# A change to a kernel

A Trainium2 kernel in raw Bass. Each change is traced through the code before it is run; then its result is given, and at the end why.

## The inputs

The reference program's inputs, by name, type and shape:

~~~text
L0_attn_x: float32 [2, 1024, 128]
L0_attn_qkv_w: float32 [384, 128]
L0_attn_qkv_b: float32 [384]
L0_attn_out_w: float32 [128, 128]
L0_attn_out_b: float32 [128]
L0_ffn_ln1_weight: float32 [128]
L0_ffn_ln1_bias: float32 [128]
L0_ffn_ln2_weight: float32 [128]
L0_ffn_ln2_bias: float32 [128]
L0_ffn_qkv_weight: float32 [256, 128]
L0_ffn_proj_weight: float32 [128, 128]
L0_ffn_router_weight: float32 [128, 8]
L0_ffn_moe_w1: float32 [8, 128, 512]
L0_ffn_moe_w2: float32 [8, 512, 128]
~~~

## The kernel

This version passes the check below. Parts that the changes do not touch are left out, as marked.

~~~python
from contextlib import ExitStack
import concourse.bass as bass
from concourse import mybir
F32 = mybir.dt.float32
BF16 = mybir.dt.bfloat16
U32 = mybir.dt.uint32
ALU = mybir.AluOpType
ACT = mybir.ActivationFunctionType
AX = mybir.AxisListType
P = 128
S = 2
N = 1024
D = 128
H = 16
DH = D // H
NB = N // P
NT = S * NB
HALF = N // 2
QUARTER = N // 4
RING = 3
WIDE_RING = 7
TURN_COLS = 32
GROUP = 4
KEPT = 2 * GROUP
SCALE = float(DH) ** -0.5
PARTS = 3
PRODUCTS = PARTS * PARTS * DH
ROW_ALIBI = PRODUCTS
ROW_MAX = ROW_ALIBI + 3 * NB
K_MAX = ROW_MAX
K_EXP = ROW_MAX + PARTS
SLOTS = 4
SAVED = (48, 16, 16, 48)
FIRST = 3
PIECE_BANK = (6, 0, 1, 5, 1, 2, 7, 0)
V_BANK = (2, 7, 6, 0)
TURN_BANK = (4, 5, 3, 4)
W_BANK, LATE_BANK, LAST_BANK = 3, 1, 2
TC = 4
UNITS_C = H // 2
UNITS = NT // TC * UNITS_C
PAIRS_C = UNITS_C // 2
PAIRS = UNITS // 2
HALVES = 2 * UNITS
SPANS = ((0, 4), (4, 4), (8, 4), (12, 2), (14, 2))
BANDS = len(SPANS)
LAST = BANDS - 1
PER_S = 2
FOURS = 24
SMALL = 3
EXPERTS = 8
TOP = 2
CAP = 640
CT = CAP // P
F = 512
FT = F // P
KV = 8
QKV = 256
EPS = 1e-5
LAST_BANKS = (6, 7, 2, 3, 4)
XW = D + 2
TO = D
WEIGHT = D + 1
SMALL_DMAS = 9
WEIGHT_DMAS = 4
FILLS = EXPERTS + TOP * NT // 8
SCATTERS = 2
LAST_GROUPS = ((0, 2), (2, 4), (4, 8), (8, 12), (12, 14), (14, 16))
(RECIP_A, RECIP_B, TURN, PROJECT, HID, STATS0, ROOT0, X1, L1, T1, QKV_MM, SCORE, EXP2, MIX, ATT_T, PROJECT2, HID2,
 STATS2, ROOT2, X2, T2, LOGITS, LESS_MAX, EXP_LOGITS, ROUTE_A, ROUTE_B, RANK, SLOT, SCATTER0, SCATTER1, SCATTER2,
 SCATTER3) = range(32)
STAGES = SCATTER3 + 1
ENTRIES = (PROJECT, T1, QKV_MM, ATT_T, PROJECT2, T2, LOGITS, RANK)
FIRST_AT = {RECIP_A: 3, RECIP_B: 4, TURN: 5, PROJECT: 6, HID: 6, STATS0: 6, ROOT0: 7, X1: 7, L1: 9, T1: 10, QKV_MM: 11,
            SCORE: 11, EXP2: 11, MIX: 11, ATT_T: 11, PROJECT2: 12, HID2: 12, STATS2: 12, ROOT2: 13, X2: 13, T2: 15,
            LOGITS: 16, LESS_MAX: 16, EXP_LOGITS: 17, ROUTE_A: 17, ROUTE_B: 18, RANK: 19, SLOT: 19, SCATTER0: 20,
            SCATTER1: 21, SCATTER2: 22, SCATTER3: 23}
AT = (
    FIRST_AT,
    FIRST_AT,
    {RECIP_A: 3, RECIP_B: 4, TURN: 5, PROJECT: 6, HID: 6, STATS0: 6, ROOT0: 7, X1: 7, L1: 9, T1: 10, QKV_MM: 11,
     SCORE: 11.5, EXP2: 12.25, MIX: 12.5, ATT_T: 13.5, PROJECT2: 14, HID2: 14, STATS2: 14.25, ROOT2: 14.25, X2: 14.5,
     T2: 15.5},
    {RECIP_A: 3, TURN: 3, PROJECT: 4.5, HID: 4.75, STATS0: 4.75, ROOT0: 4.75, X1: 5.25, L1: 6, T1: 6.75, QKV_MM: 7,
     SCORE: 7.25, EXP2: 7.5, MIX: 7.75},
)
TAIL_FIRST = ((LOGITS, 2), (ATT_T, 3))
TAIL = TAIL_FIRST + ((LESS_MAX, 2), (EXP_LOGITS, 2), (PROJECT2, 3), (ROUTE_A, 2), (HID2, 3), (STATS2, 3), (ROOT2, 3),
# ... lines 89 to 95 left out
def units_of(c):
    return UNITS_C * SPANS[c][1] // TC
def first_unit(c):
    return sum(units_of(k) for k in range(c))
def entries(stage, c):
    return SPANS[c][1] // 2 if stage == QKV_MM else 1
def hooks(half, places=range(4)):
    for place in places:
        for c in range(LAST):
            at = half + place / 4 - 2 * first_unit(c + 1)
            for stage in range(STAGES):
                if AT[c].get(stage, HALVES) == at:
                    yield stage, c
# ... lines 109 to 129 left out
EXP_PLACE, LATE_PLACE, WIDE = ring_places()
def ring_of(n):
    return n % RING if n < WIDE else (n - WIDE + RING) % WIDE_RING
def heads_in(m):
    return 4 if m >= FOURS else 2
def head_of(m, e):
    n = heads_in(m)
    u = m % (H // n)
    return 2 * n * (u // 2) + 2 * e + u % 2
def first_block(m):
    return NB // 2 + NB // 4 * ((m - FOURS) // SLOTS) if m >= FOURS else NB // 2 * (m // UNITS_C % 2)
def blocks_in(m):
    return NB // heads_in(m)
TABLES = 2
def loads_of(m):
    if m < FOURS:
        return 5 - 4 * (m == 0) + (m % UNITS_C < SLOTS)
    return (10, 10, 9, 9, 5, 5, 5, 5)[m - FOURS]
def loads_by(m):
    return sum(loads_of(k) for k in range(m % SLOTS, m + 1, SLOTS))
def body(nc, t):
    with ExitStack() as ctx:
        def sb(name, shape, dt=F32):
            return ctx.enter_context(nc.sbuf_tensor(name, shape, dt))
        def sem(name):
            return ctx.enter_context(nc.semaphore(name))
        ps = ctx.enter_context(nc.psum_tensor("ps", [P, 8, 512], F32))
# ... lines 157 to 162 left out
        before, ones = sb("before", [P, P], BF16), sb("ones", [P, P], BF16)
# ... lines 164 to 176 left out
        k_stacks = sb("k_stacks", [K_EXP, SLOTS, 2, N], BF16)
        slope_eye = sb("slope_eye", [P, H, P], BF16)
        v_unit = sb("v_unit", [P, SLOTS, NB, 4, 32])
        distance = sb("distance", [P, P], BF16)
        row_max, max_rest = sb("row_max", [P, 2, NB]), sb("max_rest", [P, 2, NB])
        max_parts, max_turned = sb("max_parts", [P, 2, TURN_COLS], BF16), sb("max_turned", [P, 2, TURN_COLS], BF16)
# ... lines 183 to 212 left out
        hot = [hots[:, k, :].rearrange("p (a e) -> p a e", e=EXPERTS) for k in range(TOP)]
        hot_any = sb("hot_any", [P, NT, EXPERTS], BF16)
        rank, slot_of, fits = (sb(n, [P, TC * EXPERTS]) for n in ("rank", "slot_of", "fits"))
        picked, slot_f = sb("picked", [P, TOP, TC * EXPERTS]), sb("slot_f", [P, TOP, TC])
        slot_u = [sb(f"slot_u{c}", [P, TOP, w], U32) for c, (_, w) in enumerate(SPANS)]
        minus_half, eps_column, root_of_eps = sb("minus_half", [P, TC]), sb("eps_column", [P, 1]), sb("root_of_eps", [P, 1])
        flat = probs[:].rearrange("p a n -> p (a n)")
        act_t = [flat[:, u * FT * CAP:(u + 1) * FT * CAP].rearrange("p (f n) -> p f n", f=FT) for u in range(2)]
        first_x = 2 * FT * CAP
        x_in = [flat[:, first_x + u * CT * XW:first_x + (u + 1) * CT * XW].rearrange("p (a w) -> p a w", a=CT)
                for u in range(2)]
        first_x_t = first_x + 2 * CT * XW
        x_in_t = [flat[:, first_x_t + u * CAP:first_x_t + (u + 1) * CAP] for u in range(2)]
        y_out = [prod_mix[:, u].rearrange("p b t d -> p (b t d)")[:, 0:CAP].rearrange("p (a d) -> p a d", a=CT)
                 for u in range(2)]
        columns = [sb(f"columns{u}", [P, CT, 2]) for u in range(2)]
        y_to = [sb(f"y_to{u}", [P, CT], U32) for u in range(2)]
        ld_w, ld_bias, ld_const, ld_slopes = sem("ld_w"), sem("ld_bias"), sem("ld_const"), sem("ld_slopes")
        ld_x = [sem(f"ld_x{g}") for g in range(NT // 4)]
        w_turned, w_kept = sem("w_turned"), sem("w_kept")
        x_turned, x_kept = sem("x_turned"), [sem(f"x_kept{g}") for g in range(NT // 4)]
        ld_columns, bq_ready, b_added = sem("ld_columns"), sem("bq_ready"), sem("b_added")
        qk_ready, qf_ready, q1_ready, r1_ready, q2_ready, q3_ready = (
            sem("qk_ready"), sem("qf_ready"), sem("q1_ready"), sem("r1_ready"), sem("q2_ready"), sem("q3_ready"))
        rest_left, rest_middle, rest_low = sem("rest_left"), sem("rest_middle"), sem("rest_low")
        rest_saved, first_loaded = sem("rest_saved"), sem("first_loaded")
        loaded_direct = sem("loaded_direct")
        parts_saved = [sem(f"parts_saved{b}") for b in range(4)]
        v_ready, v_kept, v_zeros, v_ones = sem("v_ready"), sem("v_kept"), sem("v_zeros"), sem("v_ones")
        loaded = [sem(f"loaded{k}") for k in range(SLOTS)]
        max_loaded = [sem(f"max_loaded{k}") for k in range(SLOTS)]
        max_saved = [sem(f"max_saved{b}") for b in range(2)]
        v_copied = sem("v_copied")
        mx_full, mx_used = sem("mx_full"), sem("mx_used")
        split, max_split, max_swapped = sem("split"), sem("max_split"), sem("max_swapped")
        ring_full, ring_read, pv_done, o_kept = sem("ring_full"), sem("ring_read"), sem("pv_done"), sem("o_kept")
        out_sent, heads_loaded = [sem(f"out_sent{b}") for b in range(2)], sem("heads_loaded")
# ... lines 250 to 278 left out
        E_ = EXPERTS
        block = ctx.enter_context(nc.Block())
        def width(c):
            return SPANS[c][1]
        def tiles(c):
            return range(SPANS[c][0], SPANS[c][0] + width(c))
        def chunk(c):
            return slice(SPANS[c][0], SPANS[c][0] + width(c))
        def rows_of(a, c):
            return a[:, chunk(c), :].rearrange("p a d -> p (a d)")
        def inverses_by(c):
            return sum(width(k) // 2 for k in range(c + 1))
        def keys(m, e):
            if m < FOURS:
                return k_stacks[:, m % SLOTS, e, :]
            k = 4 * (m % SLOTS) + e
            return k_late[:, k, :] if k < H // 2 else k_stacks[:, (k - H // 2) // 2, k % 2, :]
        def queries(m, e):
            n = N // heads_in(m)
            return q_stacks[:, m % SLOTS, n * e:n * (e + 1)]
        def max_pair(k):
            first_bank = RING + 2 * (k % 2)
            return ps[:, first_bank:first_bank + 2, :]
        ps_o = ps[:, 7, 0:QUARTER]
        def turn_of(m):
            return m // SLOTS + 1
        def piece(y):
            s, k = y // 4, y % 4
            return s, (0, 1, 1, 0)[k], (0, 0, 1, 1)[k]
        def late_piece(y):
            return proj[:, 1, :] if y == FIRST else proj_rest[:, y - FIRST - 1, :]
        def first_copies(y, e):
            c, half = piece(y)[1:]
            rows = slice(DH * head_of(0, e), DH * head_of(0, e) + DH)
            for i in range(PARTS):
                to = slice(PARTS * DH * i, PARTS * DH * (i + 1))
                if c == 0:
                    yield (q_stacks[to, 0, HALF * e:HALF * (e + 1)],
                           parts[rows, y, i, :].unsqueeze(1).broadcast_to([DH, PARTS, HALF]))
                else:
                    yield k_stacks[to, 0, e, HALF * half:HALF * (half + 1)], parts[rows, y, :, :]
        def fetch_group(eng, g):
            lo, hi = LAST_GROUPS[g]
            eng.dma_start(got[:, lo:hi, :], yt.rearrange("(a p k) d -> p a (k d)", p=P, k=TOP)[:, lo:hi, :]
                          ).then_inc(fetched[g], 16)
        def shared(g):
            return LAST_GROUPS[g][1] - LAST_GROUPS[g][0] < TC and g > 1
        def each_expert(eng, body):
            body(0, 0)
            with eng.Fori(0, (E_ - 4) // 2) as turn:
                for u in (1, 2):
                    body(turn * 2 + u, u % 2)
            for e in range(E_ - 3, E_):
                body(e, e % 2)
        def has(e, ahead):
            return not isinstance(e, int) or e + ahead < E_
        @block.sync
        def _(sp):
# ... lines 337 to 347 left out
            def first_stack(y):
                sp.wait_ge(q3_ready, y + 1)
                for out, src in first_copies(y, 1):
                    sp.dma_start(out, src).then_inc(loaded_direct, 16)
            def stack_of_four(m, rows):
                k = m % SLOTS
                if k < 2:
                    return k_late[rows, 4 * k:4 * (k + 1), :]
                return k_stacks[rows, 2 * (k - 2):2 * (k - 1), :, :].rearrange("r k e n -> r (k e) n")
            def load_tables(m):
                slot, n, h = m % SLOTS, heads_in(m), head_of(m, 0)
                if m < FOURS:
                    sp.dma_start(k_stacks[ROW_ALIBI:ROW_MAX, slot, :, :],
                                 t["c_alibi_k"][h:h + 3:2].rearrange("e r n -> r e n")).then_inc(loaded[slot], 16)
                elif m < FOURS + SLOTS:
                    sp.dma_start(stack_of_four(m, slice(ROW_ALIBI, ROW_MAX)),
                                 t["c_alibi_k"][h:h + 7:2].rearrange("e r n -> r e n")).then_inc(loaded[slot], 16)
                    if m < FOURS + 2:
                        sp.dma_start(stack_of_four(m, slice(ROW_MAX, K_EXP)),
                                     t["c_minus"].unsqueeze(1).broadcast_to([PARTS, 4, N])).then_inc(loaded[slot], 16)
                if m >= FOURS or m % UNITS_C < SLOTS:
                    first = P * first_block(m)
                    sp.dma_start(q_stacks[ROW_ALIBI:ROW_MAX, slot, :].rearrange("r (e n) -> r e n", e=n),
                                 t["c_alibi_q"][:, first:first + N // n].unsqueeze(1).broadcast_to(
                                     [ROW_MAX - ROW_ALIBI, n, N // n])).then_inc(loaded[slot], 16)
            def load_parts(m):
                slot, s, n = m % SLOTS, m // (2 * UNITS_C), heads_in(m)
                first = P * first_block(m)
                for e in range(n):
                    sp.dma_start(queries(m, e)[0:PRODUCTS],
                                 q_dram[s, head_of(m, e), :, :, first:first + N // n].rearrange(
                                     "p d n -> (p d) n").unsqueeze(1).broadcast_to([PARTS * DH, PARTS, N // n])
                                 ).then_inc(loaded[slot], 16)
                    if n == 2:
                        sp.dma_start(k_stacks[0:PRODUCTS, slot, e, :],
                                     k_dram[s, head_of(m, e)].rearrange("d p n -> (d p) n").unsqueeze(0).broadcast_to(
                                         [PARTS, PARTS * DH, N])).then_inc(loaded[slot], 16)
                if FOURS <= m < FOURS + SLOTS:
                    h = head_of(m, 0)
                    for i in range(PARTS):
                        sp.dma_start(stack_of_four(m, slice(PARTS * DH * i, PARTS * DH * (i + 1))),
                                     k_dram[s, h:h + 7:2].rearrange("e d p n -> (d p) e n")).then_inc(loaded[slot], 16)
            def load_max(m):
                b = m % 2
                sp.wait_ge(max_swapped, m + 1)
                sp.dma_start(max_dram[b], max_turned[:, b, :]).then_inc(max_saved[b], 16)
                sp.wait_ge(max_saved[b], 16 * (m // 2) + 16)
                sp.dma_start(q_stacks[ROW_MAX:K_EXP, m % SLOTS, :].rearrange("a (i b r) -> a i b r", i=NB, b=4),
                             max_dram[b].rearrange("(b a i) r -> a i b r", b=4, a=4)[0:PARTS]
                             ).then_inc(max_loaded[m % SLOTS], 16)
            def send_out(p):
                sp.wait_ge(o_kept, p + 1)
                sp.dma_start(out_dram[p].rearrange("r a n -> a r n"), out_t[:, p % 2, :]).then_inc(out_sent[p % 2], 16)
            def load_heads(c, first, last):
                p0, n = first_unit(c) // 2, units_of(c) // 2
                for p in range(max(p0 + last - 2, 0), p0 + last):
                    sp.wait_ge(out_sent[p % 2], 16 * (p // 2 + 1))
                rows = slice(P // n * first, P // n * last)
                if c < SMALL:
                    sp.dma_start(heads[rows, c % 2].rearrange("p q k n -> p (q k n)"),
                                 out_dram[p0 + first:p0 + last].rearrange(
                                     "p r (e a) n -> (p r e) (a n)", e=2)).then_inc(heads_loaded, 16)
                else:
                    sp.dma_start(heads[rows, c % 2, 0].rearrange("p k n -> p (k n)"),
                                 out_dram[p0 + first:p0 + last].rearrange(
                                     "p r (e a) n -> (p r e) (a n)", e=4)).then_inc(heads_loaded, 16)
            for m in range(3):
                load_tables(m)
            for y in range(3):
                first_stack(y)
            for b in range(3):
                sp.wait_ge(parts_saved[b], SAVED[b])
            load_parts(1)
            load_parts(2)
            load_max(0)
            for m in range(UNITS):
                for c in range(LAST):
                    if m == first_unit(c + 1) + 1:
                        load_heads(c, 0, units_of(c) // 2)
                if m + 3 < UNITS:
                    if m > 0:
                        sp.wait_ge(ring_full, EXP_PLACE[m - 1, NB - 1, 1] + 1)
                    if m + 3 == UNITS_C:
                        sp.wait_ge(parts_saved[3], SAVED[3])
                    if m + 3 == 2 * UNITS_C:
                        sp.wait_ge(rest_saved, 16 * sum(1 if piece(y)[1] else PARTS for y in range(4, 8)))
                    load_tables(m + 3)
                    load_parts(m + 3)
                if m + 1 < UNITS:
                    load_max(m + 1)
                if m % 2 == 0 and m >= 2:
                    send_out(m // 2 - 1)
# ... lines 440 to 442 left out
            def load_w(e, u):
                one = bass.ds(e, 1)
                sp.dma_start(w1[u][:], t["w1"][one].rearrange("o h f -> (o h) f")).then_inc(w_loaded[u], 16)
                sp.dma_start(w2[u][:], t["w2"][one].rearrange("o (a p) h -> p (o a) h", p=P)).then_inc(w_loaded[u], 16)
            def load_x(e, u):
                sp.dma_start(x_in[u], xd.rearrange("(e a p) w -> e p a w", a=CT, p=P)[bass.ds(e, 1)]
                             .rearrange("o p a w -> (o p) a w")).then_inc(x_loaded[u], 16)
# ... lines 450 to 452 left out
            def body(e, u):
                if has(e, 2):
                    sp.wait_ge(e_kept, e + 1)
                    load_x(e + 2, u)
                    sp.wait_ge(y_full, e + 1)
                    load_w(e + 2, u)
# ... lines 459 to 471 left out
        def _(pool):
            pool.dma_start(distance[:], t["c_distance"]).then_inc(ld_const, 16)
            pool.dma_start(slope_eye[:, 0:4, :], t["c_slope_eye"][0:4].rearrange("h p n -> p h n")).then_inc(ld_const, 16)
            pool.dma_start(k_stacks[ROW_MAX:K_EXP, :, :, :].rearrange("r k e n -> r (k e) n"),
                           t["c_minus"].unsqueeze(1).broadcast_to([PARTS, 2 * SLOTS, N])).then_inc(ld_const, 16)
# ... lines 477 to 497 left out
            def split_rest(y):
                s, c, half = piece(y)
                k, b = y - FIRST, y % 4
                cols = slice(half * 512, (half + 1) * 512)
                pool.wait_ge(q1_ready, y + 1)
                if k == 0:
                    pool.wait_ge(q3_ready, FIRST)
                pool.tensor_tensor(rest[:, y % 2, :], late_piece(y), parts[:, b, 0, :],
                                   ALU.subtract).then_inc(rest_left, 1)
                pool.wait_ge(rest_left, k + 1)
                pool.tensor_copy(parts[:, b, 1, :], rest[:, y % 2, :]).then_inc(rest_middle, 1)
                pool.wait_ge(rest_middle, k + 1)
                pool.tensor_tensor(parts[:, b, 2, :], rest[:, y % 2, :], parts[:, b, 1, :],
                                   ALU.subtract).then_inc(rest_low, 1)
                pool.wait_ge(rest_low, k + 1)
                saved = parts_saved[b] if y == FIRST else rest_saved
                if c == 0:
                    for i in range(PARTS):
                        pool.dma_start(q_dram[s, :, i, :, cols], parts[:, b, i, :]).then_inc(saved, 16)
                else:
                    pool.dma_start(k_dram[s, :, :, :, cols].rearrange("h d p n -> (h d) p n"),
                                   parts[:, b, :, :]).then_inc(saved, 16)
            def copy_v(m):
                slot, r, first, n = m % SLOTS, m % 2, m // (2 * UNITS_C) * H + head_of(m, 0), heads_in(m)
                pool.tensor_copy(v_unit[:, slot, :, 0:n, DH * r:DH * (r + 1)],
                                 v_all[:, first:first + 2 * n - 1:2, :, :].rearrange("p e j d -> p j e d")
                                 ).then_inc(v_copied, 1)
            def split_max(m):
                b = m % 2
                src, rst, out = row_max[:, b, :], max_rest[:, b, :], max_parts[:, b, :]
                pool.wait_ge(mx_used, NB * m + NB)
                if m >= 2:
                    pool.wait_ge(max_swapped, m - 1)
                pool.tensor_tensor(out[:, 0:NB], src, no_bits[:], ALU.add).then_inc(split, 1)
                pool.wait_ge(split, 3 * m + 1)
                pool.tensor_tensor(rst, src, out[:, 0:NB], ALU.subtract).then_inc(split, 1)
                pool.wait_ge(split, 3 * m + 2)
                pool.tensor_tensor(out[:, NB:2 * NB], rst, no_bits[:], ALU.add).then_inc(split, 1)
                pool.wait_ge(split, 3 * m + 3)
                pool.tensor_tensor(out[:, 2 * NB:3 * NB], rst, out[:, NB:2 * NB], ALU.subtract).then_inc(max_split, 1)
# ... lines 538 to 589 left out
            def inverse_root(i, src, c):
                pool.wait_ge(var_ready[src], c + 1)
                if c == 0:
                    pool.wait_ge(half_set, 2)
                pool.tensor_scalar(var_eps[i][:, chunk(c)], mv[src][:, chunk(c), 1], EPS, None,
                                   ALU.add).then_inc(var_raised[i], 1)
                pool.wait_ge(var_raised[i], c + 1)
                pool.tensor_tensor(rstd[i][:, chunk(c)], var_eps[i][:, chunk(c)], minus_half[:, 0:width(c)],
                                   ALU.pow).then_inc(rstd_ready[i], 1)
            def root_of_normed(c):
                mine = (slice(None), chunk(c))
                for k in range(2):
                    pool.wait_ge(rstd_ready[0] if k == 0 else unit_var, c + 1)
                    pool.tensor_tensor(normed_var[mine], mv[0][:, chunk(c), 1] if k == 0 else normed_var[mine],
                                       rstd[0][mine], ALU.mult).then_inc(unit_var if k == 0 else normed_var_ready, 1)
                pool.wait_ge(normed_var_ready, c + 1)
                pool.tensor_scalar(var_eps[1][mine], normed_var[mine], EPS, None, ALU.add).then_inc(var_raised[1], 1)
                pool.wait_ge(var_raised[1], c + 1)
                pool.tensor_tensor(rstd[1][mine], var_eps[1][mine], minus_half[:, 0:width(c)], ALU.pow).then_inc(rstd_ready[1], 1)
# ... lines 609 to 649 left out
                if SCATTER0 <= stage <= SCATTER3:
                    if stage == SCATTER0:
                        if c == 0:
                            pool.wait_ge(filled, 16 * FILLS)
                        pool.wait_ge(rows_ready, TOP + c + 1)
                        pool.wait_ge(slots_ready, c + 1)
                    first = (stage - SCATTER0) * SCATTERS
                    for i in range(first, first + SCATTERS):
                        k, j = i // width(c), i % width(c)
                        pool.indirect_dma_start(
                            out=xd, out_offset=bass.IndirectOffsetOnAxis(ap=slot_u[c][:, k, j:j + 1], axis=0),
                            in_=row_of[k][:, tiles(c)[j], :], in_offset=None, bounds_check=E_ * CAP - 1,
                            oob_is_err=False).then_inc(scattered, 16)
            pool.wait_ge(v_kept, 2)
            copy_v(0)
            copy_v(1)
            copy_v(2)
            split_rest(3)
            pool.dma_start(slope_eye[:, 4:H, :], t["c_slope_eye"][4:H].rearrange("h p n -> p h n")).then_inc(ld_slopes, 16)
            split_max(0)
            split_rest(4)
            split_max(1)
            for m in range(UNITS):
                for stage, c in hooks(2 * m):
                    late(stage, c)
                if m + 3 < FOURS + SLOTS:
                    if m > 0:
                        pool.wait_ge(pv_done, NB * m)
                    copy_v(m + 3)
                fetch(m)
                for stage, c in hooks(2 * m + 1):
                    late(stage, c)
                if m + 2 < UNITS:
                    split_max(m + 2)
            for stage, c in TAIL:
                late(stage, c)
            def body(e, u):
                for a in range(CT):
                    if e == E_ - 1:
                        pool.wait_ge(tile_kept, a + 1)
                    elif a == 0:
                        pool.wait_ge(y_kept, e + 1)
                    pool.indirect_dma_start(
                        out=yt, out_offset=bass.IndirectOffsetOnAxis(ap=y_to[u][:, a:a + 1], axis=0),
                        in_=y_out[u][:, a, :], in_offset=None, bounds_check=TOP * NT * P - 1,
                        oob_is_err=False).then_inc(y_sent[u], 16)
# ... lines 696 to 698 left out
        def _(pe):
            def turn_tokens(g):
                pe.wait_ge(ld_x[g], 16)
                for j in range(4):
                    mm = pe.transpose(ps[:, TURN_BANK[g], j * P:(j + 1) * P], x_tok[:, 4 * g + j, :], ident[:])
                mm.then_inc(x_turned, 1)
            def project(y):
                s, c, half = piece(y)
                g = s * 2 + half
                pe.matmul(ps[:, PIECE_BANK[y], :], w_t[:, c, :], x_t[:, g * 512:(g + 1) * 512],
                          start=True, stop=True).then_inc(qk_ready, 1)
            def project_v(g):
                for j in range(4):
                    tile = 4 * g + j
                    mm = pe.matmul(ps[:, V_BANK[g], j * P:(j + 1) * P], x_t[:, tile * P:(tile + 1) * P], w_t[:, 2, :],
                                   start=True, stop=True)
                mm.then_inc(v_ready, 1)
            pe.wait_ge(ld_w, 32)
# ... lines 717 to 755 left out
            def scores(out, lhs, rhs, m, e, at):
                mm = pe.matmul(out, lhs, rhs, start=True, stop=at is None)
                if at is not None:
                    mm = pe.matmul(out[:, at:at + P], slope_eye[:, head_of(m, e), :], distance[:], start=False, stop=True)
                return mm
            def max_half(m, i, h):
                k, e = NB * m + i, i // blocks_in(m)
                blk = first_block(m) + i % blocks_in(m)
                if h == 0 and k >= 2:
                    pe.wait_ge(mx_used, k - 1)
                mm = scores(max_pair(k)[:, h, :], q_stacks[0:K_MAX, m % SLOTS, P * i:P * (i + 1)],
                            keys(m, e)[0:K_MAX, HALF * h:HALF * (h + 1)], m, e, P * (blk % 4) if blk // 4 == h else None)
                if h == 1:
                    mm.then_inc(mx_full, 1)
            def ring_bank(n):
                if RING <= n < WIDE:
                    pe.wait_ge(ring_read, n - RING + 1)
                elif n == WIDE:
                    pe.wait_ge(mx_used, NB * UNITS)
                elif n >= WIDE + WIDE_RING - RING:
                    pe.wait_ge(ring_read, max(WIDE, n - WIDE_RING + 1))
                return ps[:, ring_of(n), :]
            def exp_half(m, j, e):
                n, per = N // heads_in(m), heads_in(m) // 2
                out, at = ring_bank(EXP_PLACE[m, j, e]), P * (j - first_block(m))
                for i in range(per):
                    mm = scores(out[:, n * i:n * (i + 1)], keys(m, per * e + i)[0:K_EXP, P * j:P * (j + 1)],
                                queries(m, per * e + i)[0:K_EXP], m, per * e + i, at if 0 <= at < n else None)
                mm.then_inc(ring_full, 1)
            def values(m, group, half):
                for j in range(GROUP * group, GROUP * (group + 1)):
                    if j % GROUP == 2:
                        for stage, c in (hooks(half, (3,)) if half < HALVES else TAIL_FIRST):
                            late(stage, c)
                    if j == 0:
# ... lines 791 to 800 left out
            def late(stage, c):
# ... lines 802 to 804 left out
                if stage == PROJECT:
                    pe.wait_ge(heads_kept, c + 1)
                    out = ring_bank(n)
                    for j in range(w):
                        mm = pe.matmul(out[:, j * P:(j + 1) * P], turned[:, b, j * P:(j + 1) * P],
                                       wo_t[:] if c < SMALL else wo_last[:], start=True, stop=True)
                if stage == T1:
                    pe.wait_ge(l1_ready, c + 1)
# ... lines 813 to 815 left out
                if stage == QKV_MM:
                    pe.wait_ge(ring_read, LATE_PLACE[T1, c] + 1)
                    for j in range(w):
                        if j % 2 == 0:
                            out = ring_bank(n + j // 2)
                        mm = pe.matmul(out[:, (j % 2) * QKV:(j % 2 + 1) * QKV], turned[:, b, j * P:(j + 1) * P],
                                       wq_t[:], start=True, stop=True)
                        if j % 2 == 1 and j < w - 1:
                            mm.then_inc(ring_full, 1)
                if stage == ATT_T:
                    if c < PER_S:
                        mm = pe.matmul(ring_bank(n), wv_t[:], turned[:, b, :], start=True, stop=True)
                    else:
                        pe.wait_ge(att_ready, c - PER_S + 1)
                        out = ring_bank(n)
                        for j in range(w):
                            mm = pe.transpose(out[:, j * P:(j + 1) * P], l1[:, b, j, :], ident[:])
                if stage == PROJECT2:
                    pe.wait_ge(ring_read, LATE_PLACE[ATT_T, c] + 1)
                    out = ring_bank(n)
                    for j in range(w):
                        mm = pe.matmul(out[:, j * P:(j + 1) * P], turned[:, b, j * P:(j + 1) * P], wp_t[:],
                                       start=True, stop=True)
                if stage == T2:
                    pe.wait_ge(x2_ready, c + 1)
# ... lines 841 to 843 left out
                if stage == LOGITS:
                    if c == 0:
                        pe.wait_ge(small_loaded, 16 * SMALL_DMAS)
                    pe.wait_ge(ring_read, LATE_PLACE[T2, c] + 1)
                    out = ring_bank(n)
                    for j in range(w):
                        mm = pe.matmul(out[:, j * EXPERTS:(j + 1) * EXPERTS], turned[:, b, j * P:(j + 1) * P],
                                       router[:], start=True, stop=True)
                if stage == RANK:
                    pe.wait_ge(hot_ready, c + 1)
                    out = ring_bank(n)[:, 0:w * EXPERTS]
                    pe.matmul(out, before[:], hot_any[:, chunk(c), :].rearrange("p a e -> p (a e)"),
                              start=True, stop=False)
                    end = tiles(c)[-1]
                    for a in range(end):
                        lo = max(a + 1 - tiles(c)[0], 0)
                        mm = pe.matmul(out[:, lo * EXPERTS:], ones[:],
                                       hot_any[:, a, :].unsqueeze(1).broadcast_to([P, w - lo, EXPERTS]),
                                       start=False, stop=(a == end - 1))
                mm.then_inc(ring_full, 1)
            pe.wait_ge(ld_const, 16 * 3)
            pe.wait_ge(x_kept[3], 1)
            pe.wait_ge(first_loaded, 16 * 3 * PARTS)
            pe.wait_ge(loaded[0], 16 * TABLES)
            for m in range(2):
                if m == 1:
                    pe.wait_ge(loaded[1], 16 * loads_by(1))
                for i in range(NB):
                    if m == 0 and i == 1:
                        pe.wait_ge(qf_ready, 4)
                        pe.wait_ge(v_kept, 3)
                    if m == 0 and i == GROUP:
                        pe.wait_ge(loaded_direct, 16 * 3 * PARTS)
                    for h in range(2):
                        max_half(m, i, h)
                    first_work(NB * m + i)
            pe.wait_ge(ld_slopes, 16)
            pe.wait_ge(late_kept, 6)
            pe.wait_ge(qf_ready, 8)
            for m in range(UNITS):
                for group in range(2):
                    half = 2 * m + group
                    for j in range(GROUP * group, GROUP * (group + 1)):
                        if j % 2 == 0:
                            for stage, c in hooks(half, (j % GROUP // 2,)):
                                late(stage, c)
                        if j == 0:
                            pe.wait_ge(max_loaded[m % SLOTS], 16 * turn_of(m))
                            if m + 2 < UNITS:
                                pe.wait_ge(loaded[(m + 2) % SLOTS], 16 * loads_by(m + 2))
                        if m + 2 < UNITS:
                            for h in range(2):
                                max_half(m + 2, j, h)
                        for e in range(2):
                            exp_half(m, j, e)
                    for stage, c in hooks(half, (2,)):
                        late(stage, c)
                    if group == 1:
                        values(m, 0, half)
                    elif m > 0:
                        values(m - 1, 1, half)
            values(UNITS - 1, 1, HALVES)
            for stage, c in TAIL[len(TAIL_FIRST):]:
                late(stage, c)
            def turn_x(e, u):
                pe.wait_ge(x_loaded[u], (e // 2 + 1) * 16 if isinstance(e, int) else (e - u) * 8 + 16)
                if not (isinstance(e, int) and e < 1):
                    pe.wait_ge(e_kept, e)
                for a in range(CT):
                    mm = pe.transpose(ps[:, a // 4, (a % 4) * P:(a % 4 + 1) * P], x_in[u][:, a, 0:D], ident[:])
                mm.then_inc(e_turned, 1)
            def up(e, u):
                pe.wait_ge(e_kept, e + 1)
                if not (isinstance(e, int) and e < 2):
                    pe.wait_ge(w_loaded[u], e // 2 * 32 if isinstance(e, int) else (e - u) * 16)
                for f in range(FT):
                    if not (isinstance(e, int) and e == 0 and f < 2):
                        pe.wait_ge(h_kept, e * FT + (f - 1))
                    for h in range(2):
                        mm = pe.matmul(ps[:, 2 + 2 * (f % 2) + h, 0:CAP // 2], w1[u][:, f * P:(f + 1) * P],
                                       x_in_t[u][:, h * CAP // 2:(h + 1) * CAP // 2], start=True, stop=True)
                    mm.then_inc(h_full, 1)
            def down(e, u):
                if not (isinstance(e, int) and e < 1):
                    pe.wait_ge(y_kept, e)
                for f in range(FT):
                    pe.wait_ge(h_kept, e * FT + (f + 1))
                    for a in range(CT):
                        mm = pe.matmul(ps[:, 6 + a // 4, (a % 4) * P:(a % 4 + 1) * P],
                                       act_t[u][:, f, a * P:(a + 1) * P], w2[u][:, f, :],
                                       start=(f == 0 and a % 4 == 0), stop=(f == FT - 1 and a in (3, CT - 1)))
                mm.then_inc(y_full, 1)
# ... lines 936 to 939 left out
            def down_last(e, u):
                pe.wait_ge(h_kept, e * FT + FT)
                pe.wait_ge(y_kept, e)
                for a in range(CT):
                    for f in range(FT):
                        mm = pe.matmul(ps[:, LAST_BANKS[a], 0:P], act_t[u][:, f, a * P:(a + 1) * P], w2[u][:, f, :],
                                       start=(f == 0), stop=(f == FT - 1))
                    mm.then_inc(tile_full, 1)
            def body(e, u):
                if has(e, 1):
                    turn_x(e + 1, 1 - u)
                if isinstance(e, int) and e == E_ - 1:
                    down_last(e, u)
                    return
                down(e, u)
                if has(e, 1):
                    up(e + 1, 1 - u)
            each_expert(pe, body)
        @block.scalar
        def _(act):
# ... lines 960 to 963 left out
            def project(y):
                c, b = piece(y)[1], y % 2
                out = late_piece(y) if y >= FIRST else proj[:, b, :]
                act.wait_ge(qk_ready, y + 1)
                if y in (2, 3):
                    act.wait_ge(r1_ready, y - 1)
                act.activation(out, ps[:, PIECE_BANK[y], :], ACT.Identity,
                               bias=(bias_q_scaled[:, 0:1] if c == 0 else bias_qk[:, 1:2]),
                               scale=(SCALE if c == 0 else 1.0)).then_inc(qf_ready, 1)
                act.wait_ge(qf_ready, y + 1)
                if y >= 4:
                    act.wait_ge(parts_saved[y % 4], SAVED[y % 4])
                act.copy(parts[:, y % 4, 0, :], out).then_inc(q1_ready, 1)
            def save(y):
                s, c, half = piece(y)
                cols = slice(half * 512, (half + 1) * 512)
                if c == 0:
                    for b, ready in enumerate((q1_ready, q2_ready, q3_ready)):
                        act.wait_ge(ready, y + 1)
                        act.dma_start(q_dram[s, :, b, :, cols], parts[:, y % 4, b, :]).then_inc(parts_saved[y % 4], 16)
                else:
                    act.wait_ge(q3_ready, y + 1)
                    act.dma_start(k_dram[s, :, :, :, cols].rearrange("h d p n -> (h d) p n"),
                                 parts[:, y % 4, :, :]).then_inc(parts_saved[y % 4], 16)
            def second_part(y):
                act.wait_ge(r1_ready, y + 1)
                act.copy(parts[:, y % 4, 1, :], rest[:, y % 2, :]).then_inc(q2_ready, 1)
# ... lines 991 to 1018 left out
            def exponent(m, j, e):
                n, k = EXP_PLACE[m, j, e], NB * m + j
                act.wait_ge(ring_full, n + 1)
                if e == 0 and k >= KEPT:
                    act.wait_ge(pv_done, k - KEPT + 1)
                act.activation(probs[:, k % KEPT, HALF * e:HALF * (e + 1)], ps[:, ring_of(n), :],
                               ACT.Exp).then_inc(ring_read, 1)
            def keep_out(p):
                act.wait_ge(pv_done, NB * (2 * p + 2))
                if p >= 2:
                    act.wait_ge(out_sent[p % 2], 16 * (p // 2))
                act.copy(out_t[:, p % 2, :], ps_o).then_inc(o_kept, 1)
# ... lines 1031 to 1087 left out
            def body(e, u):
                for f in range(FT):
                    act.wait_ge(h_full, e * FT + (f + 1))
                    if not (isinstance(e, int) and e < 2) and f == 0:
                        act.wait_ge(y_full, e - 1)
                    act.activation(act_t[u][:, f, :].rearrange("p (h n) -> p h n", h=2),
                                   ps[:, 2 + 2 * (f % 2):4 + 2 * (f % 2), 0:CAP // 2],
                                   ACT.Gelu).then_inc(h_kept, 1)
# ... lines 1096 to 1119 left out
        def _(dve):
# ... lines 1121 to 1125 left out
            def keep_turned(g):
                dve.wait_ge(x_turned, g + 1)
                dve.tensor_copy(x_t[:, g * 512:(g + 1) * 512], ps[:, TURN_BANK[g], :]).then_inc(x_kept[g], 1)
# ... lines 1129 to 1131 left out
            def third_part(y):
                dve.wait_ge(q2_ready, y + 1)
                dve.wait_ge(r1_ready, y + 1)
                dve.tensor_tensor(parts[:, y % 4, 2, :], rest[:, y % 2, :], parts[:, y % 4, 1, :],
                                  ALU.subtract).then_inc(q3_ready, 1)
            def second_left(y):
                dve.wait_ge(q1_ready, y + 1)
                if y >= 2:
                    dve.wait_ge(q3_ready, y - 1)
                dve.tensor_tensor(rest[:, y % 2, :], proj[:, y % 2, :], parts[:, y % 4, 0, :],
                                  ALU.subtract).then_inc(r1_ready, 1)
            def keep_v(g):
                s, blk = g // 2, 4 * (g % 2)
                dve.wait_ge(v_ready, g + 1)
                for a in range(4):
                    last = dve.tensor_tensor(
                        v_all[:, s * H:(s + 1) * H, blk + a, :],
                        ps[:, V_BANK[g], a * P:(a + 1) * P].rearrange("p (h d) -> p h d", h=H),
                        bias_all[:, :, 2, :], ALU.add)
                last.then_inc(v_kept, 1)
# ... lines 1152 to 1159 left out
            def reduce_row(m, i):
                k = NB * m + i
                dve.wait_ge(mx_full, k + 1)
                dve.tensor_reduce(row_max[:, m % 2, i:i + 1], max_pair(k).rearrange("p a n -> p (a n)"),
                                  AX.X, ALU.max).then_inc(mx_used, 1)
            def swap_max(m):
                b = m % 2
                dve.wait_ge(max_split, m + 1)
                if m >= 2:
                    dve.wait_ge(max_saved[b], 16 * (m // 2))
                dve.transpose(max_turned[:, b, :], max_parts[:, b, :]).then_inc(max_swapped, 1)
            n = [0]
            def done(ins):
                n[0] += 1
                ins.then_inc(chain, 1)
                dve.wait_ge(chain, n[0])
            def norm_stats(i, src, c):
                for j in range(width(c)):
                    last = dve.bn_stats(stats[:, i, j, :], src[:, j, :])
                done(last)
                for j, a in enumerate(tiles(c)):
                    last = dve.bn_aggr(mv[i][:, a, :], stats[:, i, j, :])
                last.then_inc(var_ready[i], 1)
            def head_cols(c, pos, lo):
                first = tiles(c)[0] - NB * (1 - pos)
                return qkv[:, first:first + width(c), :].rearrange("p b (g c) -> p b g c", g=KV)[:, :, :, lo:lo + DH]
            def query_head(a, pos, r):
                return a[:, :, pos, :].rearrange("p b (g r d) -> p b r g d", g=KV, r=2)[:, :, r]
            def top_one(k, left, w):
                bc = lambda a: a[:, 0:w].unsqueeze(2).broadcast_to([P, w, EXPERTS])
                order = expert_rank[:].rearrange("p (a e) -> p a e", e=EXPERTS)[:, 0:w]
                done(dve.tensor_reduce(top[k][:, 0:w], left[:, 0:w], AX.X, ALU.max))
                done(dve.tensor_tensor(cand[:, 0:w], left[:, 0:w], bc(top[k]), ALU.is_equal))
                done(dve.tensor_tensor(cand[:, 0:w], cand[:, 0:w], order, ALU.mult))
                done(dve.tensor_reduce(best[:, 0:w], cand[:, 0:w], AX.X, ALU.max))
                done(dve.tensor_tensor(hot[k][:, 0:w], order, bc(best), ALU.is_equal))
# ... lines 1196 to 1283 left out
                        dve.tensor_tensor(row_of[k][:, chunk(c), WEIGHT], top[k][:, 0:w], top_sum[:, 0:w], ALU.mult)
                if stage == SLOT:
                    we = w * EXPERTS
                    dve.wait_ge(ring_read, LATE_PLACE[RANK, c] + 1)
                    done(dve.tensor_tensor(slot_of[:, 0:we], rank[:, 0:we], expert_base[:, 0:we], ALU.add))
                    done(dve.scalar_tensor_tensor(out=fits[:, 0:we], in0=rank[:, 0:we], scalar=float(CAP),
                                                  in1=slot_of[:, 0:we], op0=ALU.is_lt, op1=ALU.mult))
                    done(dve.tensor_tensor(picked[:, :, 0:we], hots[:, :, 0:we], fits[:, 0:we].unsqueeze(1).broadcast_to(
                        [P, TOP, we]), ALU.mult))
                    done(dve.tensor_reduce(slot_f[:, :, 0:w], picked[:, :, 0:we].rearrange(
                        "p k (a e) -> p k a e", e=EXPERTS), AX.X, ALU.add))
                    dve.tensor_scalar(slot_u[c][:], slot_f[:, :, 0:w], float(EXPERTS * CAP), None,
                                      ALU.add).then_inc(slots_ready, 1)
                    dve.wait_ge(slots_ready, c + 1)
            for m in range(-2, UNITS):
                for i in range(NB):
                    if m + 2 < UNITS:
                        reduce_row(m + 2, i)
                    if i == 2 and 0 <= m + 1 < UNITS:
                        swap_max(m + 1)
                    if i % GROUP == GROUP - 1 and m >= 0:
                        for stage, c in hooks(2 * m + i // GROUP):
                            late(stage, c)
            for stage, c in TAIL:
                late(stage, c)
            def keep_x(e, u):
                dve.wait_ge(e_turned, e + 1)
                if not (isinstance(e, int) and e < 2):
                    dve.wait_ge(h_full, e * FT - FT)
                    dve.wait_ge(y_kept, e - 1)
                dve.tensor_copy(columns[u][:], x_in[u][:, :, TO:XW])
                dve.tensor_scalar(x_in_t[u], ps[:, 0:2, :].rearrange("p a n -> p (a n)")[:, 0:CAP],
                                  ln[:, 2:3], ln[:, 3:4], ALU.mult, ALU.add).then_inc(e_kept, 1)
            def keep_y(e, u):
                dve.wait_ge(y_full, e + 1)
                if not (isinstance(e, int) and e < 2):
                    dve.wait_ge(y_sent[u], (e - u) * (16 * CT // 2))
                dve.wait_ge(e_kept, e + 1)
                dve.tensor_copy(y_to[u][:], columns[u][:, :, 0])
                for a in range(CT):
                    last = dve.tensor_scalar(y_out[u][:, a, :], ps[:, 6 + a // 4, (a % 4) * P:(a % 4 + 1) * P],
                                             columns[u][:, a, 1:2], None, ALU.mult)
                last.then_inc(y_kept, 1)
# ... lines 1327 to 1371 left out
def constants():
    import numpy as np
    def bf16_bits(a):
        return (np.asarray(a, np.float32).view(np.uint32) >> 16).astype(np.uint16)
# ... lines 1376 to 1383 left out
    eye = np.eye(P)
    distance = -np.abs(np.arange(P)[:, None] - np.arange(P)[None, :])
    rows, cols = np.arange(P)[:, None], np.arange(P)[None, :]
    experts_ = np.arange(EXPERTS)
    return {
# ... lines 1389 to 1391 left out
        "c_minus": bf16_bits(-np.ones((PARTS, N))),
        "c_slope_eye": bf16_bits(slope[:, None, None] * eye[None]),
        "c_distance": bf16_bits(distance),
        "c_before": bf16_bits(rows < cols),
        "c_experts": np.stack([np.tile(EXPERTS - experts_, TC),
                               np.tile(CAP * experts_ - EXPERTS * CAP, TC)]).astype(np.float32),
# ... lines 1398 to 1400 left out
def program(nc, t):
    t["q_dram"] = nc.dram_tensor("q_dram", [S, H, PARTS, DH, N], BF16).ap()
    t["k_dram"] = nc.dram_tensor("k_dram", [S, H, DH, PARTS, N], BF16).ap()
    t["out_dram"] = nc.dram_tensor("out_dram", [PAIRS, 2 * DH, 8, QUARTER], F32).ap()
    t["max_dram"] = nc.dram_tensor("max_dram", [2, P, TURN_COLS], BF16).ap()
    t["xd"] = nc.dram_tensor("xd", [EXPERTS * CAP, XW], F32).ap()
    t["yt"] = nc.dram_tensor("yt", [TOP * NT * P, D], F32).ap()
    body(nc, t)
NAMES = {
# ... lines 1410 to 1414 left out
def kernel(**inputs):
# ... lines 1416 to 1421 left out
    for short, value in {**named, **constants()}.items():
        a = _np.ascontiguousarray(value)
        arrays[f"in_{short}"] = a
        ap = nc.dram_tensor(f"in_{short}", a.shape, mybir.dt.from_np(a.dtype), kind="ExternalInput").ap()
        t[short] = ap.bitcast(BF16) if a.dtype == _np.uint16 else ap
    t["out"] = nc.dram_tensor("out_0", [S, N, D], F32, kind="ExternalOutput").ap()
# ... lines 1428 to 1430 left out
~~~

## The check

Each version is built for the chip and then run in the instruction-level simulator with its race detector on. The run must end, and the outputs must be finite and agree with the reference within bounds. A version can fail by a data race, a semaphore race, a deadlock, NaN or inf, wrong values, a read of memory that it has not written, or a refusal by the build. The simulator fills memory that was never written with NaN and refuses most reads of bytes that still belong to an earlier tile. The race detector takes semaphore waits and drains, with what follows from them, as order. Queue order serves between TensorE's matmuls and transposes, except in the row-tile case below; on another engine it does not order a compute instruction's write after an earlier compute instruction's read, whatever the distance. It also counts as data races, when nothing orders them, two engines on one PSUM bank and 32-partition quadrant, reads included; two matmuls from different row tiles of one tiling mode into one bank and quadrant; and two Pool instructions in which different Q7 cores both read or both write the same 16 partitions, the cores being counted from each operand's start partition. A wait on an engine's compute instruction covers its earlier compute instructions. Most reads of SBUF or PSUM bytes last written under another tensor's name are refused, padding included.

## Change 1, to the kernel above

~~~diff
--- before.py
+++ after.py
@@ -65,6 +65,7 @@
 WEIGHT_DMAS = 4
 FILLS = EXPERTS + TOP * NT // 8
 SCATTERS = 2
+IDLE_TURNS = 11
 LAST_GROUPS = ((0, 2), (2, 4), (4, 8), (8, 12), (12, 14), (14, 16))
 (RECIP_A, RECIP_B, TURN, PROJECT, HID, STATS0, ROOT0, X1, L1, T1, QKV_MM, SCORE, EXP2, MIX, ATT_T, PROJECT2, HID2,
  STATS2, ROOT2, X2, T2, LOGITS, LESS_MAX, EXP_LOGITS, ROUTE_A, ROUTE_B, RANK, SLOT, SCATTER0, SCATTER1, SCATTER2,
@@ -418,6 +419,7 @@
             for b in range(3):
                 sp.wait_ge(parts_saved[b], SAVED[b])
             load_parts(1)
+            sp.wait_ge(loaded[1], 16 * loads_by(1))
             load_parts(2)
             load_max(0)
             for m in range(UNITS):
@@ -665,8 +667,9 @@
             copy_v(1)
             copy_v(2)
             split_rest(3)
-            pool.dma_start(slope_eye[:, 4:H, :], t["c_slope_eye"][4:H].rearrange("h p n -> p h n")).then_inc(ld_slopes, 16)
+            pool.dma_start(slope_eye[:, 4:8, :], t["c_slope_eye"][4:8].rearrange("h p n -> p h n")).then_inc(ld_slopes, 16)
             split_max(0)
+            pool.dma_start(slope_eye[:, 8:H, :], t["c_slope_eye"][8:H].rearrange("h p n -> p h n")).then_inc(ld_slopes, 16)
             split_rest(4)
             split_max(1)
             for m in range(UNITS):
@@ -862,6 +865,9 @@
                                        start=False, stop=(a == end - 1))
                 mm.then_inc(ring_full, 1)
             pe.wait_ge(ld_const, 16 * 3)
+            for _ in range(IDLE_TURNS):
+                pe.matmul(max_pair(0)[:, 0, :], distance[:], slope_eye[:, 0:4, :].rearrange("p h n -> p (h n)"),
+                          start=True, stop=True)
             pe.wait_ge(x_kept[3], 1)
             pe.wait_ge(first_loaded, 16 * 3 * PARTS)
             pe.wait_ge(loaded[0], 16 * TABLES)
@@ -881,6 +887,8 @@
             pe.wait_ge(late_kept, 6)
             pe.wait_ge(qf_ready, 8)
             for m in range(UNITS):
+                if m == 2:
+                    pe.wait_ge(ld_slopes, 32)
                 for group in range(2):
                     half = 2 * m + group
                     for j in range(GROUP * group, GROUP * (group + 1)):
@@ -1299,7 +1307,7 @@
                 for i in range(NB):
                     if m + 2 < UNITS:
                         reduce_row(m + 2, i)
-                    if i == 2 and 0 <= m + 1 < UNITS:
+                    if i == (0 if m < 0 else 2) and 0 <= m + 1 < UNITS:
                         swap_max(m + 1)
                     if i % GROUP == GROUP - 1 and m >= 0:
                         for stage, c in hooks(2 * m + i // GROUP):
~~~

### Trace

1. The diff, in order.
 - `IDLE_TURNS = 11`: a constant.
 - SP: `sp.wait_ge(loaded[1], 16 * loads_by(1))` between `load_parts(1)` and `load_parts(2)`.
 - Pool: the load of `slope_eye[:, 4:H]` becomes two, 4:8 before `split_max(0)` and 8:16 after it, both adding 16 to `ld_slopes`.
 - PE: 11 matmuls into `max_pair(0)[:, 0, :]`, ahead of `x_kept[3]`.
 - PE: `ld_slopes` 32 at m == 2; the older `pe.wait_ge(ld_slopes, 16)` stays.
 - DVE: `swap_max(0)` moves from i = 2 to i = 0 of m = -1.

2. SP wait. `loads_of(1)` = 5 + 1 = 6, and `loads_by(1)` sums k = 1 only, so the target is 96. `load_tables(1)` gives two DMAs and `load_parts(1)` gives two for each of two e: six, 96. The next user of slot 1 is m = 5, issued at SP turn 2, later on the same queue. The wait is reachable and takes the full count. `load_parts(1)` waits on nothing after it, so SP only slows down.

3. Idle matmuls, operands. `distance` is [128,128] bf16 and `slope_eye[:, 0:4, :]` flattens to [128,512] bf16. Both come from Pool DMAs on `ld_const`, whose three DMAs total 48, and `pe.wait_ge(ld_const, 16 * 3)` stands in front. The output is 512 fp32, exactly one bank. Later `max_half(0, 0, 0)` writes the same 512 columns with `start=True`, so the idle product survives nowhere.

4. Idle matmuls, bank. `max_pair(0)` starts at RING + 0 = 3, so the bank is 3. `TURN_BANK[2]` = 3 as well, and ScalarE copies it out. Can PE write bank 3 before that copy ends? `pe.wait_ge(x_kept[3], 1)` used to cover it, since a wait on a ScalarE compute instruction covers its earlier compute instructions, but it now follows the idle matmuls. The PE lines that would wait for `x_kept[2]` are left out. One printed line bears on it: at m = 0, i = 1, `pe.wait_ge(v_kept, 3)` frees bank 6 (`V_BANK[2]`) for `max_pair(1)`. So `project_v(2)`, which reads tokens of group 2 and needs `x_kept[2]`, was issued either before the loop or in `first_work(0)`. Before the loop is likelier, but it stays unproved.

5. Which heads are read when. `head_of(m, e)` for n = 2: m = 0 gives 0, 2; m = 1 gives 1, 3; m = 2 gives 4, 6; m = 3 gives 5, 7; m = 4 gives 8, 10. The first two max units use 0 to 3. PE turn m = 0 runs `max_half(2, ...)`, needing 4 and 6, behind `ld_slopes` 16. Turn m = 2 runs `max_half(4, ...)`, needing 8, behind 32. The head split matches the waits if 16 means that the first DMA landed.

6. Does 16 mean that? Pool issues DMA A (4:8), then `split_max(0)`, then DMA B (8:16). `split_max(0)` waits for `mx_used` 8 and for `split` 1 to 3. Those come from DVE's reductions and Pool's own instructions, and PE's unit 0 scores wait for `ld_const`, `loaded` and the like, never for `ld_slopes` in a printed line. So nothing printed makes A complete before B is issued. PE reaches the wait for 16 after unit 1's scores, with B already free to be in flight: B needs only unit 0's rows. Nor does B wait for anything after PE's wait.

7. The increments. Per the Trainium skill's DMA engine page, a DMA's 16 engines each post +1 independently, and two DMAs in flight sharing one semaphore let a wait pass on the later one's early completions. With A at 15 and B at 1 the wait for 16 passes while part of heads 4 to 7 is missing. Being on one Pool queue does not help, since that page denies completion order. The wait for 32 is a total and is sound. The wait for 16 can be met by different increments.

8. `swap_max(0)` at i = 0. DVE has done `reduce_row(0, 0..7)` and `reduce_row(1, 0)`, so `mx_used` is 9 and `split_max(0)` has its 8. Pool's earlier `split_rest(3)` needs `q1_ready` 4 and `q3_ready` 3, from pieces 0 to 3, and PE itself needs `qf_ready` 4 at i = 1 of unit 0. For m = -2, m + 1 = -1 and no swap occurs. `swap_max(1)` stays at m = 0, i = 2. No cycle appears.

9. Weighing. The `ld_slopes` wait for 16 is faulty in every schedule that order allows, and it is a semaphore fault; the early read of `slope_eye` is its consequence. A bank 3 race would come earlier if the unseen lines lack the `x_kept[2]` wait, which is less likely. Forecast: a semaphore race on `ld_slopes`.

Verdict before the run: it fails with a semaphore race (chance of passing: 7 in 100).

### Result

The version failed with a semaphore race.

~~~text
SemaphoreRace: PE (I-1548) waits for semaphore $103 ld_slopes >= 16, which can be met by Pool (I-591) (incremented it to 16) and also by Pool (I-600) (incremented it to 32): on hardware the wait may pass after either.
~~~

## Trying a fix

Step 7 found this fault: PE's wait for `ld_slopes` >= 16 (I-1548) can be met by Pool I-591, the 4:8 load, or by I-600, the 8:16 load. The second load's increments must be ordered after the first's; a Pool wait before that load supplies this.

~~~diff
--- before.py
+++ after.py
@@ -670,4 +670,5 @@
             pool.dma_start(slope_eye[:, 4:8, :], t["c_slope_eye"][4:8].rearrange("h p n -> p h n")).then_inc(ld_slopes, 16)
             split_max(0)
+            pool.wait_ge(ld_slopes, 16)
             pool.dma_start(slope_eye[:, 8:H, :], t["c_slope_eye"][8:H].rearrange("h p n -> p h n")).then_inc(ld_slopes, 16)
             split_rest(4)
~~~

When Pool waits, only the 4:8 load has been issued on `ld_slopes`, so 16 means that it landed. The 8:16 load then adds its 16 after the increments PE's first wait counted, and 32 remains the total. The first load depends on nothing behind the new wait, so no cycle arises. The remaining risk is a hidden race in bank 3 between the idle matmuls and ScalarE's copy of group 2; left-out lines likely order these, so a pass is expected. Chance of passing: 87 in 100.

The patched version passed the check.

The patched version passes, which bears out that ordering the 8:16 load behind the 4:8 load removes the race; it was not run on a chip. The patch cures the fault but gives up the overlap of the two loads and holds back Pool's later work, `split_rest(4)` first, until the 4:8 load has landed. A separate semaphore for the 8:16 load, with the wait at `m == 2` on it, would keep both. The "must" in the try is too strict: increments ordered after PE's wait for 16 would not race with it either. Which left-out lines keep bank 3 in order remains a guess.

## Why change 1 failed

The rule is in the Trainium skill's DMA engine page: while two DMAs on one semaphore are in flight, a count below their total does not tell which of them has landed. It becomes safe when the second DMA's increments are ordered after the wait, or after the increments that the wait counted. The kernel before the change was protected by having one DMA, `slope_eye[:, 4:H, :]`, on the semaphore. A chip could be harmed as well, with slopes that had not yet been loaded used in the scores (not run).

The trace in hindsight. Steps 6 and 7 decided it, and they hold.

Step 4 rested on left-out lines: the wait that frees bank 3 from ScalarE's copy of group 2 is not printed, and "before the loop is likelier" was a guess. The patched version keeps the idle matmuls in the same place and passes, which settles that doubt for the checker, as it does for the SP wait and the earlier `swap_max(0)` beside the other lines of the change; no run tested any of them alone.

To carry over. When one DMA is split into two on the same semaphore, check each wait below the total: unless the second DMA is issued only after that wait or after the first has landed, the wait does not prove that the first has landed.
